# A change to a kernel

A Trainium2 kernel in raw Bass. Each change is traced through the code before it is run; then its result is given, and at the end why.

## The inputs

From the reference program:

~~~python
kernel_name = 'mk_conv_preact_d1_conv_nchw256_r4_664ca6'
_drawn_inputs = setup_inputs
def setup_inputs(seed: int=0):
    np.random.seed(seed)
    _w = jnp.asarray
    def _rec_inputs():
        import jax
        import jax.numpy as jnp
        _gk = jax.random.key(seed)
        x = -0.0003929 + 0.9999 * jax.random.normal(jax.random.fold_in(_gk, 1), (16, 64, 16, 16), jnp.float32)
        return x
    x = _rec_inputs()
    def _L0_conv_setup():
        import jax, jax.numpy as jnp
        import numpy as np
        HEADS = 8
        DIM_HEAD = 16
        DIM = 64
        HIDDEN = HEADS * DIM_HEAD
        EPS = 1e-05
        def group_norm(x, w, b, groups, eps=EPS):
            B, C, H, W = x.shape
            xg = x.reshape(B, groups, C // groups, H, W)
            mu = xg.mean(axis=(2, 3, 4), keepdims=True)
            var = xg.var(axis=(2, 3, 4), keepdims=True)
            xg = (xg - mu) * jax.lax.rsqrt(var + eps)
            x = xg.reshape(B, C, H, W)
            return x * w[None, :, None, None] + b[None, :, None, None]
        key = jax.random.key(seed)
        ks = jax.random.split(key, 4)
        B, H, W = (16, 16, 16)
        x = jax.random.normal(ks[0], (B, DIM, H, W), dtype=jnp.float32)
        qkv_w = jax.random.normal(ks[1], (3 * HIDDEN, DIM), dtype=jnp.float32) * 0.02
        qkv_b = jnp.zeros((3 * HIDDEN,), dtype=jnp.float32)
        out_w = jax.random.normal(ks[2], (DIM, HIDDEN), dtype=jnp.float32) * 0.02
        out_b = jnp.zeros((DIM,), dtype=jnp.float32)
        gn1_w = jnp.ones((DIM,), dtype=jnp.float32)
        gn1_b = jnp.zeros((DIM,), dtype=jnp.float32)
        gn2_w = jnp.ones((DIM,), dtype=jnp.float32)
        gn2_b = jnp.zeros((DIM,), dtype=jnp.float32)
        return {'x': x, 'gn1_w': gn1_w, 'gn1_b': gn1_b, 'qkv_w': qkv_w, 'qkv_b': qkv_b, 'out_w': out_w, 'out_b': out_b, 'gn2_w': gn2_w, 'gn2_b': gn2_b}
    _L0_conv_all = _L0_conv_setup()
    _L0_conv_in = {k: v for k, v in _L0_conv_all.items() if k in ('gn1_w', 'gn1_b', 'qkv_w', 'qkv_b', 'out_w', 'out_b', 'gn2_w', 'gn2_b')}
    del _L0_conv_all
    return {'x': x, 'L0_conv_gn1_w': _L0_conv_in['gn1_w'], 'L0_conv_gn1_b': _L0_conv_in['gn1_b'], 'L0_conv_qkv_w': _L0_conv_in['qkv_w'], 'L0_conv_qkv_b': _L0_conv_in['qkv_b'], 'L0_conv_out_w': _L0_conv_in['out_w'], 'L0_conv_out_b': _L0_conv_in['out_b'], 'L0_conv_gn2_w': _L0_conv_in['gn2_w'], 'L0_conv_gn2_b': _L0_conv_in['gn2_b']}
def setup_inputs(seed=0):
    import zlib
    import numpy as np
    out = dict(_drawn_inputs(seed))
    spreads = {'L0_conv_gn1_w': (1.0, 0.6),
     'L0_conv_gn1_b': (0.0, 0.507),
     'L0_conv_qkv_b': (0.0, 0.1),
     'L0_conv_out_b': (0.0, 0.1),
     'L0_conv_gn2_w': (1.0, 0.2),
     'L0_conv_gn2_b': (0.0, 0.1)}
    factors = {'L0_conv_qkv_w': 3.233}
    for name, (base, spread) in spreads.items():
        noise = np.random.default_rng([zlib.crc32(name.encode()), seed]).standard_normal(out[name].shape)
        drawn = base * np.exp(spread * noise) if base else spread * noise
        out[name] = jnp.asarray(drawn.astype(out[name].dtype))
    for name, factor in factors.items():
        out[name] = (out[name] * factor).astype(out[name].dtype)
    return out
~~~

## The kernel

This version passes the check below. Parts that the changes do not touch are left out, as marked.

~~~python
import numpy as np
import concourse.bass as bass
import concourse.mybir as mybir
from contextlib import ExitStack
F32 = mybir.dt.float32
F32R = mybir.dt.float32r
ALU = mybir.AluOpType
ACT = mybir.ActivationFunctionType
AX = mybir.AxisListType
IMAGES, CHANNELS, SIDE = 16, 64, 16
PIX = SIDE * SIDE
HEADS, DIM = 8, 16
HIDDEN = HEADS * DIM
PAIRS = IMAGES // 2
P = 2 * CHANNELS
CHUNKS = PIX // 128
BLOCKS = 2 * CHUNKS
GROUPS = 32
GROUP_CH = CHANNELS // GROUPS
EPS = 1e-5
QSCALE = DIM ** -0.5
GROUPED = ((0, 1), (1, 4), (4, 8))
LAST = len(GROUPED) - 1
DMA = 16
GN1_W, GN1_B, OUT_B, GN2_W, GN2_B, LOW_ROW, PARAMS = range(7)
TILE = 64
TILES = HIDDEN // TILE
CENTER, AVG_IMAGE, MATRICES = slice(0, P), slice(P, 2 * P), 2 * P + TILE
HEAD_MASK = slice(2 * P, 2 * P + TILE)
Q, KV = slice(0, HIDDEN), slice(HIDDEN, 3 * HIDDEN)
FOLDS = CHANNELS + 1
IMAGE_SIZE = CHANNELS * PIX
EARLY = 2
DIRECT = 4
WARM = (7, 4, 7, 4, 6, 1)
def attention_kernel(nc, x, params, weights, b_qkv, matrices, out):
    ctx = ExitStack()
    with ctx:
        def sb(name, shape, dt=F32):
            return ctx.enter_context(nc.sbuf_tensor(name, shape, dt))
        def sem(name):
            return ctx.enter_context(nc.semaphore(name))
        def bank(name, shape):
            return ctx.enter_context(nc.psum_tensor(name, shape, F32))
        x_sb = sb("x_sb", [P, PAIRS, PIX])
        par_avg = sb("par_avg", [P, PARAMS + P])
        par, avg_group = par_avg[:, 0:PARAMS], par_avg[:, PARAMS:PARAMS + P]
        mats = sb("mats", [P, MATRICES])
        w_all = sb("w_all", [P, 3 * HIDDEN + FOLDS])
        w_f, wo_sb = w_all[:, 0:3 * HIDDEN], w_all[:, 3 * HIDDEN:]
        brow = sb("brow", [P, 3 * HIDDEN])
        bhigh = sb("bhigh", [P, 3 * HIDDEN], F32R)
        bsplit = sb("bsplit", [P, 3 * HIDDEN], F32R)
        ones = sb("ones", [P, 128], F32R)
# ... lines 55 to 57 left out
        dev = sb("dev", [P, PAIRS])
        dev2 = sb("dev2", [P, PAIRS])
        gvar = sb("gvar", [P, PAIRS])
        minus_mean_x = sb("minus_mean_x", [P, PAIRS])
        scaled_mean = sb("scaled_mean", [P, PAIRS])
        pow_in = sb("pow_in", [P, 2, PAIRS])
        rstd = sb("rstd", [P, 2, PAIRS])
        minus_half = sb("minus_half", [P, PAIRS])
        coef_a = sb("coef_a", [P, PAIRS])
        mean_a = sb("mean_a", [P, PAIRS])
        coef_b = sb("coef_b", [P, PAIRS])
# ... lines 69 to 86 left out
        obc = sb("obc", [P, 1])
# ... lines 88 to 97 left out
        kv_ps = [bank(f"kv_ps{u}", [128, 2, CHUNKS, 2, HEADS, DIM]) for u in range(2)]
        q_ps = bank("q_ps", [128, 2, 2, PIX])
        o_ps = [bank(f"o_ps{u}", [128, 512]) for u in range(2)]
        MEAN, VAR = PIX + 2 * TILE, PIX + 2 * TILE + 1
        AVG, OBC = 512 - 2 * PAIRS, 512 - 2 * PAIRS - 1
        gavg_banks = (o_ps[0], o_ps[1], o_ps[1])
        x_in = [sem(f"x_in{n}") for n in range(len(GROUPED))]
        par_in, mats_in, w_in, b_in = (sem(n) for n in ("par_in", "mats_in", "w_in", "b_in"))
        half_ready, b_zero, ones_ready, scales_ready = sem("half_ready"), sem("b_zero"), sem("ones_ready"), sem("scales_ready")
        w_ready, bhigh_ready, b_ready = sem("w_ready"), sem("bhigh_ready"), sem("b_ready")
        wsum_step, wsum_ready = sem("wsum_step"), sem("wsum_ready")
        obc_ready = sem("obc_ready")
        xstat_ready, xmv_ready, gavg_done = sem("xstat_ready"), sem("xmv_ready"), sem("gavg_done")
        dev_ready, dev2_ready, gvar_ready = sem("dev_ready"), sem("dev2_ready"), sem("gvar_ready")
        mean_x_ready, scaled_ready = sem("mean_x_ready"), sem("scaled_ready")
        pow_ready, rstd_ready, mean_a_ready = sem("pow_ready"), sem("rstd_ready"), sem("mean_a_ready")
        pow0_ready, rstd0_ready, mean_r_ready = sem("pow0_ready"), sem("rstd0_ready"), sem("mean_r_ready")
        coef_ready, rest_ready = sem("coef_ready"), sem("rest_ready")
# ... lines 116 to 122 left out
        ctx_done, ctxm_ready, fold_done, fold_ready = (
            sem("ctx_done"), sem("ctxm_ready"), sem("fold_done"), sem("fold_ready"))
# ... lines 125 to 132 left out
        def folded(image):
            return slice(image * FOLDS, (image + 1) * FOLDS)
        def o_of(p):
            if p == PAIRS - 1:
                return kv_ps[(p - 1) % 2][:, 0, :, :, :, :].rearrange("p c t g d -> p (c t g d)")
            return o_ps[p % 2][:]
# ... lines 139 to 146 left out
        def there(p):
            return 0 <= p < PAIRS
        def wait(eng, semaphore, value):
            if value > 0:
                eng.wait_ge(semaphore, value)
        def group_of(p):
            return next(g for g, (a, b) in enumerate(GROUPED) if p < b)
        def of(tensor, p):
            return tensor[:, p:p + 1]
        block = ctx.enter_context(nc.Block())
        @block.sync
        def _(sp):
            x_pair = x.rearrange("(p b) c n -> p (b c) n", b=2)
            o_pair = out.rearrange("(p b) c n -> p (b c) n", b=2)
            for n, (a, b) in enumerate(GROUPED):
                sp.dma_start(x_sb[:, a:b, :], x_pair[a:b].rearrange("p c n -> c p n")).then_inc(x_in[n], DMA)
                if n == 0:
                    sp.dma_start(w_all[:, 0:3 * HIDDEN + CHANNELS], weights).then_inc(w_in, DMA)
            for p in range(PAIRS):
                sp.wait_ge(res_ready, p + 1)
                sp.dma_start(o_pair[p], res[:, p, :]).then_inc(stored, DMA)
            sp.wait_ge(stored, DMA * PAIRS)
        @block.gpsimd
        def _(pool):
            nc.gpsimd.memset(brow[:], 0.0).then_inc(b_zero, 1)
            nc.gpsimd.memset(minus_half[:], -0.5).then_inc(half_ready, 1)
            nc.gpsimd.memset(scales[:].bitcast(F32), QSCALE).then_inc(scales_ready, 1)
            def group_rstd(g):
                a, b = GROUPED[g]
                pool.wait_ge(pow_ready, g + 1)
                nc.gpsimd.tensor_tensor(rstd[:, 1, a:b], pow_in[:, 1, a:b], minus_half[:, a:b],
                                        ALU.pow).then_inc(rstd_ready, 1)
            def residual_rstd():
                pool.wait_ge(pow0_ready, 1)
                nc.gpsimd.tensor_tensor(rstd[:, 0, :], pow_in[:, 0, :], minus_half[:],
                                        ALU.pow).then_inc(rstd0_ready, 1)
            def key_sums(p):
                if not 0 <= p < PAIRS - 1:
                    return
                r = p % 2
                pool.wait_ge(kexp_ready, p + 1)
                wait(pool, tree_step, 3 * p)
                e = ek[:, r, :].rearrange("p (g d) -> p g d", d=DIM)
                nc.gpsimd.tensor_tensor(tree[:], e[:, :, 0:8], e[:, :, 8:16], ALU.add).then_inc(tree_step, 1)
                pool.wait_ge(tree_step, 3 * p + 1)
                nc.gpsimd.tensor_tensor(tree2[:], tree[:, :, 0:4], tree[:, :, 4:8],
                                        ALU.add).then_inc(tree_step, 1)
                pool.wait_ge(tree_step, 3 * p + 2)
                wait(pool, ksum_ready, p)
                nc.gpsimd.tensor_tensor(tree3[:], tree2[:, :, 0:2], tree2[:, :, 2:4],
                                        ALU.add).then_inc(tree_step, 1)
                pool.wait_ge(tree_step, 3 * p + 3)
                wait(pool, rks_ready, p - 1)
                nc.gpsimd.tensor_tensor(ks[:, r, :], tree3[:, :, 0], tree3[:, :, 1],
                                        ALU.add).then_inc(ksum_ready, 1)
            def gn2_scale(p):
                if not there(p):
                    return
                r = p % 2
                pool.wait_ge(ve_ready, p + 1)
                wait(pool, coef_o_ready, p - 1)
                nc.gpsimd.tensor_tensor(orstd[:, r:r + 1], ve[:, r:r + 1], minus_half[:, 0:1],
                                        ALU.pow).then_inc(gn2_ready, 1)
            def residual(p):
                if not there(p):
                    return
                pool.wait_ge(rest_ready, 1)
                shift = of(rest0, p)
                if p < DIRECT:
                    pool.wait_ge(bias_o_ready, p + 1)
                    shift = of(bias_o, p % 2)
                nc.gpsimd.tensor_scalar(skip[:, p, :], x_sb[:, p, :], of(coef_p, p), shift,
                                        ALU.mult, ALU.add).then_inc(skip_ready, 1)
            pool.wait_ge(half_ready, 1)
            group_rstd(0)
            group_rstd(1)
            key_sums(0)
            key_sums(1)
            key_sums(2)
            group_rstd(2)
            residual_rstd()
            for i in range(3, PAIRS - 1):
                gn2_scale(i - 3)
                residual(i - 3)
                key_sums(i)
            gn2_scale(PAIRS - 4)
            for p in range(PAIRS - 4, PAIRS):
# ... lines 234 to 236 left out
        @block.scalar
        def _(act):
            act.dma_start(par_avg[:], params).then_inc(par_in, DMA)
            act.wait_ge(b_zero, 1)
            act.dma_start(brow[0:97:32, :], b_qkv).then_inc(b_in, DMA)
            act.dma_start(mats[:], matrices).then_inc(mats_in, DMA)
            act.preload_act_table(ACT.Exp)
            def bias_high():
                act.wait_ge(b_in, DMA)
                nc.scalar.activation(bhigh[:], brow[:], ACT.Copy).then_inc(bhigh_ready, 1)
            def affine(p):
                if not EARLY <= p < PAIRS:
                    return
                act.wait_ge(coef_ready, group_of(p) + 1)
                for image in range(2):
                    wait(act, kv_done[image], p - 1)
                    wait(act, q_done[image], p - 1)
                nc.scalar.activation(xn[:, p % 2, :], x_sb[:, p, :], ACT.Identity, bias=of(coef_b, p),
                                     scale=of(coef_a, p)).then_inc(xn_ready[p % 2], 1)
            def key_exp(p):
                if not there(p):
                    return
                r = p % 2
                act.wait_ge(ksub_ready, p + 1)
                nc.scalar.activation(ek[:, r, :], ek[:, r, :], ACT.Exp).then_inc(kexp_ready, 1)
            def query_exp(p):
                if not there(p):
                    return
                r = p % 2
                act.wait_ge(qmax_ready, p + 1)
                wait(act, out_done, p - 2)
                wait(act, rq_ready, p - 2)
                for image in range(2):
                    last = nc.scalar.activation(eq[:, p % 3, image, :], q_ps[:, image, 0, :], ACT.Exp,
                                                bias=nqmax[:, r, image:image + 1],
                                                accum_out=qs[:, p % 3, image:image + 1])
                last.then_inc(qexp_ready, 1)
# ... lines 274 to 284 left out
            def squares(p):
                if not there(p):
                    return
                r = p % 2
                act.wait_ge(out_done, p + 1)
                act.wait_ge(nb_ready, p + 1)
                wait(act, var_done, p - 1)
                nc.scalar.activation(osq[:, r, :], o_of(p)[:, 0:PIX], ACT.Square, bias=of(nb, r),
                                     accum_out=of(ssq, r)).then_inc(ssq_ready, 1)
            def centred(p):
# ... lines 295 to 297 left out
                if p - 2 >= DIRECT:
                    act.wait_ge(res_ready, p - 1)
                nc.scalar.activation(oc[:, r, :], o_of(p)[:, 0:PIX], ACT.Identity,
                                     bias=of(nb, r)).then_inc(oc_ready, 1)
            bias_high()
            key_exp(0)
            query_exp(0)
            for i in range(1, PAIRS - 1):
                affine(i + 1)
                fold_copy(i - 2)
                key_exp(i)
                squares(i - 2)
                centred(i - 2)
                query_exp(i)
            key_exp(PAIRS - 1)
# ... lines 313 to 323 left out
        def _(pe):
            def warm_up(count, to):
                for n in range(count):
                    nc.tensor.matmul(to, ones[:], ones[:].unsqueeze(1).broadcast_to([P, 4, 128]),
                                     start=True, stop=True, skip_group_check=True)
            def group_average(g):
                a, b = GROUPED[g]
                pe.wait_ge(xmv_ready, g + 1)
                if g == 2:
                    pe.wait_ge(pow_ready, 2)
                    pe.wait_ge(obc_ready, 1)
                ins = nc.tensor.matmul(gavg_banks[g][:, AVG:AVG + 2 * (b - a)], avg_group,
                                       xmv[:, a:b, :], start=True, stop=True, skip_group_check=True)
                if g == 1:
                    pe.wait_ge(mats_in, DMA)
                    ins = nc.tensor.matmul(gavg_banks[g][:, OBC:OBC + 1], mats[:, CENTER],
                                           par[:, OUT_B:OUT_B + 1], start=True, stop=True,
                                           skip_group_check=True)
                ins.then_inc(gavg_done, 1)
            def bias(p):
                r = p % 2
                wait(pe, vs_ready, p - 1)
                pe.wait_ge(b_ready, 1)
                for image in range(2):
                    nc.tensor.matmul(kv_ps[r][:, image, :, :, :, :], ones[rows(image), :],
                                     bsplit[rows(image), KV].unsqueeze(1).broadcast_to(
                                         [CHANNELS, CHUNKS, 2 * HIDDEN]),
                                     start=True, stop=False, skip_group_check=True)
            def keys_values(p):
                if not there(p):
                    return
                r = p % 2
                pe.wait_ge(xn_ready[r], p // 2 + 1)
                for chunk in range(CHUNKS):
                    for image in range(2):
# ... lines 359 to 364 left out
            def queries(p):
# ... lines 366 to 370 left out
                pe.wait_ge(w_ready, 1)
                pe.wait_ge(scales_ready, 1)
                for image in range(2):
                    nc.tensor.matmul(q_ps[:, image, 0, :], bsplit[rows(image), Q], scales[rows(image), 0:PIX],
# ... lines 375 to 378 left out
            def context(p):
                if not there(p):
                    return
                r = p % 2
                pe.wait_ge(vs_ready, p + 1)
                if p < PAIRS - 1:
                    if p - 2 < DIRECT:
                        wait(pe, res_ready, p - 1)
                    else:
                        pe.wait_ge(ve_ready, p - 1)
                if p < 2:
                    pe.wait_ge(pow_ready, 2 * p + 1)
                for image in range(2):
                    for chunk in range(CHUNKS):
                        for t in range(TILES):
                            part = slice(t * TILE, (t + 1) * TILE)
# ... lines 395 to 401 left out
            def folds(p):
                if not there(p):
                    return
                pe.wait_ge(ctxm_ready, p + 1)
                wait(pe, wsum_ready, 1)
                for image in range(2):
                    for t in range(TILES):
                        part = slice(t * TILE, (t + 1) * TILE)
                        nc.tensor.matmul(o_of(p)[part, folded(image)], ctxm[part, image, :], wo_sb[part, :],
                                         start=(image == 0), stop=True,
                                         skip_group_check=True).then_inc(fold_done, 1)
            def means(p):
                if not there(p):
                    return
                r = p % 2
                pe.wait_ge(fold_ready, p + 1)
                for image in range(2):
                    nc.tensor.matmul(o_of(p)[rows(image), MEAN:MEAN + 1],
                                           qs[:, p % 3, image:image + 1].broadcast_to([HIDDEN, CHANNELS]),
                                           fold[:, r, image, CHANNELS:FOLDS], start=True, stop=True,
                                           skip_group_check=True)
            def outputs(p):
                if not there(p):
                    return
                r = p % 2
                pe.wait_ge(fold_ready, p + 1)
                pe.wait_ge(qexp_ready, p + 1)
                for image in range(2):
                    ins = nc.tensor.matmul(o_of(p)[rows(image), 0:PIX], fold[:, r, image, 0:CHANNELS],
                                           eq[:, p % 3, image, :], start=True, stop=True, skip_group_check=True)
                ins.then_inc(out_done, 1)
            def variance(p):
                if not there(p):
                    return
                r = p % 2
                pe.wait_ge(ssq_ready, p + 1)
                if p < DIRECT:
                    pass
                elif p < PAIRS - 3:
                    pe.wait_ge(oc_ready, p - DIRECT + 1)
                elif p < PAIRS - 1:
                    pe.wait_ge(qexp_ready, PAIRS)
                else:
                    pe.wait_ge(vs_ready, PAIRS)
                nc.tensor.matmul(var_of(p), mats[:, AVG_IMAGE], of(ssq, r),
                                 start=True, stop=True, skip_group_check=True).then_inc(var_done, 1)
            early = kv_ps[1][:, 0, :, :, :, :]
            pe.wait_ge(ones_ready, 1)
            warm_up(WARM[0], early)
            pe.wait_ge(par_in, DMA)
            group_average(0)
            warm_up(WARM[1], early)
            bias(0)
            pe.wait_ge(w_in, DMA)
            keys_values(0)
            group_average(1)
            queries(0)
            warm_up(WARM[2], early)
            bias(1)
            keys_values(1)
            queries(1)
            warm_up(WARM[3], o_ps[0][:])
            for i in range(1, PAIRS - 1):
                folds(i - 2)
                if i > 1:
                    queries(i)
                means(i - 2)
                outputs(i - 2)
                bias(i + 1)
                keys_values(i + 1)
                variance(i - 2)
                if i == 1:
                    group_average(2)
                context(i - 1)
            folds(PAIRS - 3)
            queries(PAIRS - 1)
            pe.wait_ge(ve_ready, PAIRS - 3)
            warm_up(WARM[4], o_of(PAIRS - 2))
            context(PAIRS - 2)
            means(PAIRS - 3)
            outputs(PAIRS - 3)
            warm_up(WARM[5], kv_ps[0][:, 1, :, :, :, :])
            context(PAIRS - 1)
            folds(PAIRS - 2)
            variance(PAIRS - 3)
# ... lines 487 to 492 left out
            variance(PAIRS - 1)
        @block.vector
        def _(dve):
            nc.vector.memset(ones[:].bitcast(F32), 1.0).then_inc(ones_ready, 1)
            def raw_stats(p):
                dve.wait_ge(x_in[group_of(p)], DMA)
                nc.vector.bn_stats(xstat[:, p, :], x_sb[:, p, :]).then_inc(xstat_ready, 1)
            def channel_moments(g):
                a, b = GROUPED[g]
                for p in range(a, b):
                    dve.wait_ge(xstat_ready, p + 1)
                    ins = nc.vector.bn_aggr(xmv[:, p, :], xstat[:, p, :])
                ins.then_inc(xmv_ready, 1)
            def group_variance(g):
                a, b = GROUPED[g]
                avg = gavg_banks[g][:, AVG:AVG + 2 * (b - a)].rearrange("p (a t) -> p a t", t=2)
                dve.wait_ge(gavg_done, g + 1)
                nc.vector.tensor_tensor(dev[:, a:b], xmv[:, a:b, 0], avg[:, :, 0],
                                        ALU.subtract).then_inc(dev_ready, 1)
                nc.vector.tensor_scalar(minus_mean_x[:, a:b], avg[:, :, 0], -1.0, None,
                                        ALU.mult).then_inc(mean_x_ready, 1)
                dve.wait_ge(dev_ready, g + 1)
                if b - a == 1:
                    nc.vector.tensor_scalar(gvar[:, a:b], dev[:, a:b], dev[:, a:b], avg[:, 0, 1:2], ALU.mult,
                                            ALU.add).then_inc(gvar_ready, 1)
                else:
                    nc.vector.tensor_tensor(dev2[:, a:b], dev[:, a:b], dev[:, a:b],
                                            ALU.mult).then_inc(dev2_ready, 1)
                    dve.wait_ge(dev2_ready, g)
                    nc.vector.tensor_tensor(gvar[:, a:b], dev2[:, a:b], avg[:, :, 1],
                                            ALU.add).then_inc(gvar_ready, 1)
                dve.wait_ge(gvar_ready, g + 1)
                nc.vector.tensor_scalar(pow_in[:, 1, a:b], gvar[:, a:b], 1.0 + EPS, EPS * EPS,
                                        ALU.mult, ALU.add).then_inc(pow_ready, 1)
                dve.wait_ge(mean_x_ready, g + 1)
                dve.wait_ge(par_in, DMA)
                nc.vector.tensor_scalar(scaled_mean[:, a:b], minus_mean_x[:, a:b], par[:, GN1_W:GN1_W + 1],
                                        None, ALU.mult).then_inc(scaled_ready, 1)
            def group_coefficients(g):
                a, b = GROUPED[g]
                dve.wait_ge(rstd_ready, g + 1)
                dve.wait_ge(scaled_ready, g + 1)
                if b - a == 1:
                    nc.vector.tensor_scalar(coef_a[:, a:b], rstd[:, 1, a:b], par[:, GN1_W:GN1_W + 1], None,
                                            ALU.mult)
                    nc.vector.tensor_scalar(coef_b[:, a:b], rstd[:, 1, a:b], scaled_mean[:, a:b],
                                            par[:, GN1_B:GN1_B + 1], ALU.mult,
                                            ALU.add).then_inc(coef_ready, 1)
                else:
                    nc.vector.tensor_tensor(mean_a[:, a:b], rstd[:, 1, a:b], scaled_mean[:, a:b],
                                            ALU.mult).then_inc(mean_a_ready, 1)
                    nc.vector.tensor_scalar(coef_a[:, a:b], rstd[:, 1, a:b], par[:, GN1_W:GN1_W + 1], None,
                                            ALU.mult)
                    dve.wait_ge(mean_a_ready, g)
                    nc.vector.tensor_scalar(coef_b[:, a:b], mean_a[:, a:b], par[:, GN1_B:GN1_B + 1], None,
                                            ALU.add).then_inc(coef_ready, 1)
            def residual_variance():
                nc.vector.tensor_scalar(pow_in[:, 0, :], gvar[:], EPS, None, ALU.add).then_inc(pow0_ready, 1)
            def residual_coefficients():
                dve.wait_ge(rstd0_ready, 1)
                nc.vector.tensor_tensor(mean_r[:], rstd[:, 0, :], minus_mean_x[:],
                                        ALU.mult).then_inc(mean_r_ready, 1)
                nc.vector.tensor_scalar(coef_p[:], rstd[:, 0, :], 1.0, None, ALU.add)
                dve.wait_ge(mean_r_ready, 1)
                nc.vector.tensor_scalar(rest0[:], mean_r[:], par[:, GN2_B:GN2_B + 1], None,
                                        ALU.add).then_inc(rest_ready, 1)
            def affine(p):
                dve.wait_ge(coef_ready, group_of(p) + 1)
                nc.vector.tensor_scalar(xn[:, p, :], x_sb[:, p, :], of(coef_a, p), of(coef_b, p), ALU.mult,
                                        ALU.add).then_inc(xn_ready[p], 1)
            def prepare_weights():
                dve.wait_ge(w_in, DMA)
                nc.vector.tensor_scalar(w_f[:, Q], w_f[:, Q], QSCALE, None, ALU.mult).then_inc(w_ready, 1)
            def sum_output_weights():
                nc.vector.tensor_reduce(wo_sb[:, CHANNELS:FOLDS], wo_sb[:, 0:CHANNELS], AX.X,
                                        ALU.add).then_inc(wsum_step, 1)
            def mean_output_weights():
                dve.wait_ge(wsum_step, 1)
                nc.vector.tensor_scalar(wo_sb[:, CHANNELS:FOLDS], wo_sb[:, CHANNELS:FOLDS], 1.0 / IMAGE_SIZE,
                                        None, ALU.mult).then_inc(wsum_ready, 1)
            def prepare_bias():
                dve.wait_ge(bhigh_ready, 1)
                nc.vector.scalar_tensor_tensor(out=bsplit[:], in0=bhigh[:].bitcast(F32),
                                               scalar=par[:, LOW_ROW:LOW_ROW + 1], in1=brow[:],
                                               op0=ALU.mult, op1=ALU.add).then_inc(b_ready, 1)
# ... lines 578 to 584 left out
            def key_max(p):
                if not there(p):
                    return
                for image in range(2):
                    dve.wait_ge(kv_done[image], p + 1)
                wait(dve, ksub_ready, p)
                nc.vector.tensor_reduce(kmx[:], half_of(p, 0), AX.X, ALU.max).then_inc(kmax_ready, 1)
            def key_shift(p):
                if not there(p):
                    return
                r = p % 2
                dve.wait_ge(kmax_ready, p + 1)
                wait(dve, ctx_done, TILES * (p - 1))
                nc.vector.tensor_tensor(per_head(ek[:, r, :]), half_of(p, 0), spread(kmx[:]),
                                        ALU.subtract).then_inc(ksub_ready, 1)
            def query_max(p):
                if not there(p):
                    return
                for image in range(2):
                    dve.wait_ge(q_done[image], p + 1)
                wait(dve, qexp_ready, p - 1)
                nc.vector.tensor_reduce(nqmax[:, p % 2, :], q_ps[:, :, 0, :], AX.X, ALU.max,
                                        negate=True).then_inc(qmax_ready, 1)
            def key_norm(p):
                if not there(p):
                    return
                dve.wait_ge(ksum_ready, p + 1)
                wait(dve, vs_ready, p)
                nc.vector.reciprocal(rks[:], ks[:, p % 2, :]).then_inc(rks_ready, 1)
# ... lines 614 to 619 left out
            def scale_values(p):
                if not there(p):
                    return
                r = p % 2
                dve.wait_ge(rks_ready, p + 1)
                wait(dve, ctx_done, TILES * (p - 1))
                nc.vector.tensor_tensor(per_head(vs[:, r, :]), half_of(p, 1), spread(rks[:]),
                                        ALU.mult).then_inc(vs_ready, 1)
            def query_norm(p):
                if not there(p):
                    return
                r = p % 2
                dve.wait_ge(qexp_ready, p + 1)
                wait(dve, fold_ready, p - 1)
                nc.vector.reciprocal(rq[:, r, :], qs[:, p % 3, :]).then_inc(rq_ready, 1)
            def mask_context(p):
                if not there(p):
                    return
                r = p % 2
                dve.wait_ge(ctx_done, TILES * (p + 1))
                wait(dve, fold_done, 2 * TILES * p)
                nc.vector.tensor_tensor(ctxm[:], context_of(p),
                                        mats[:, HEAD_MASK].unsqueeze(1).broadcast_to([P, 2, TILE]),
                                        ALU.mult).then_inc(ctxm_ready, 1)
            def output_bias():
                dve.wait_ge(gavg_done, 2)
                nc.vector.tensor_copy(obc[:], gavg_banks[1][:, OBC:OBC + 1]).then_inc(obc_ready, 1)
            def minus_mean(p):
                if not there(p):
                    return
                r = p % 2
                wait(dve, obc_ready, 1)
                dve.wait_ge(out_done, p + 1)
                if p - 2 < DIRECT:
# ... lines 654 to 659 left out
            def variance_eps(p):
                if not there(p):
                    return
                r = p % 2
                dve.wait_ge(var_done, p + 1)
                wait(dve, gn2_ready, p - 1)
                nc.vector.tensor_scalar(of(ve, r), var_of(p), 1.0 / PIX, EPS, ALU.mult,
                                        ALU.add).then_inc(ve_ready, 1)
            def output_scale(p):
# ... lines 669 to 674 left out
                if p < DIRECT:
# ... lines 676 to 678 left out
                    nc.vector.tensor_scalar(of(bias_o, r), of(coef_o, r), of(nb, r), of(rest0, p), ALU.mult,
                                            ALU.add).then_inc(bias_o_ready, 1)
            def finish(p):
                if not there(p):
                    return
# ... lines 684 to 691 left out
                nc.vector.scalar_tensor_tensor(out=res[:, p, :], in0=centre, scalar=of(coef_o, r),
                                               in1=skip[:, p, :], op0=ALU.mult,
                                               op1=ALU.add).then_inc(res_ready, 1)
            raw_stats(0)
            channel_moments(0)
            group_variance(0)
            prepare_bias()
            group_coefficients(0)
            affine(0)
            for p in range(1, 4):
                raw_stats(p)
            channel_moments(1)
            prepare_weights()
            key_max(0)
            group_variance(1)
            key_shift(0)
            group_coefficients(1)
            affine(1)
            query_max(0)
            output_bias()
            sum_output_weights()
            raw_stats(4)
            mean_output_weights()
            key_max(1)
            key_shift(1)
            key_norm(0)
            scale_values(0)
            query_max(1)
            for p in range(5, PAIRS):
                raw_stats(p)
            channel_moments(2)
            query_norm(0)
            for i in range(2, PAIRS - 1):
                key_max(i)
                variance_eps(i - 3)
                mask_context(i - 2)
                if i == 3:
                    group_coefficients(2)
                    residual_coefficients()
                key_shift(i)
                output_scale(i - 3)
                key_norm(i - 1)
                scale_values(i - 1)
                finish(i - 3)
                minus_mean(i - 2)
                query_max(i)
                query_norm(i - 1)
                if i == 2:
                    group_variance(2)
                    residual_variance()
            key_max(PAIRS - 1)
            variance_eps(PAIRS - 4)
            mask_context(PAIRS - 3)
            key_shift(PAIRS - 1)
            query_max(PAIRS - 1)
            key_norm(PAIRS - 2)
# ... lines 748 to 769 left out
def kernel(**inputs):
    import concourse.bacc as bacc
    from concourse.bass_utils import run_bass_kernel_spmd
    arr = {k: np.ascontiguousarray(v) for k, v in inputs.items()}
# ... lines 774 to 780 left out
    matrices = np.concatenate([np.eye(P) - image, image, heads], axis=1).astype(np.float32)
    data = {
        "x": arr["x"].reshape(IMAGES, CHANNELS, PIX),
        "params": np.concatenate([params, group.astype(np.float32)], axis=1),
        "weights": np.concatenate([np.concatenate([arr["L0_conv_qkv_w"].T] * 2), arr["L0_conv_out_w"].T], axis=1),
        "b_qkv": np.stack([arr["L0_conv_qkv_b"]] * 4),
        "matrices": matrices,
    }
    nc = bacc.Bacc("TRN2", target_bir_lowering=False, num_devices=1)
    args = [nc.dram_tensor(n + "_dram", a.shape, mybir.dt.from_np(a.dtype), kind="ExternalInput").ap()
            for n, a in data.items()]
    out = nc.dram_tensor("out_dram", (IMAGES, CHANNELS, PIX), F32, kind="ExternalOutput").ap()
# ... lines 793 to 796 left out
~~~

## The check

Each version is built for the chip and then run in the instruction-level simulator with its race detector on. The run must end, and the outputs must be finite and agree with the reference within bounds. A version can fail by a data race, a semaphore race, a deadlock, NaN or inf, wrong values, a read of memory that it has not written, or a refusal by the build. The simulator fills memory that was never written with NaN and refuses most reads of bytes that still belong to an earlier tile. The race detector takes semaphore waits and drains, with what follows from them, as order. Queue order serves between TensorE's matmuls and transposes, except in the row-tile case below; on another engine it does not order a compute instruction's write after an earlier compute instruction's read, whatever the distance. It also counts as data races, when nothing orders them, two engines on one PSUM bank and 32-partition quadrant, reads included; two matmuls from different row tiles of one tiling mode into one bank and quadrant; and two Pool instructions in which different Q7 cores both read or both write the same 16 partitions, the cores being counted from each operand's start partition. A wait on an engine's compute instruction covers its earlier compute instructions. Most reads of SBUF or PSUM bytes last written under another tensor's name are refused, padding included.

## Change 1, to the kernel above

~~~diff
--- before.py
+++ after.py
@@ -19,8 +19,8 @@
 GROUP_CH = CHANNELS // GROUPS
 EPS = 1e-5
 QSCALE = DIM ** -0.5
-GROUPED = ((0, 1), (1, 4), (4, 8))
-LAST = len(GROUPED) - 1
+LOADED = ((0, 1), (1, 2), (2, 4), (4, 8))
+GROUPED = ((0, 2), (2, 4), (4, 8))
 DMA = 16
 GN1_W, GN1_B, OUT_B, GN2_W, GN2_B, LOW_ROW, PARAMS = range(7)
 TILE = 64
@@ -32,7 +32,7 @@
 IMAGE_SIZE = CHANNELS * PIX
 EARLY = 2
 DIRECT = 4
-WARM = (7, 4, 7, 4, 6, 1)
+WARM = (8, 4, 3, 4, 5, 6, 1)
 def attention_kernel(nc, x, params, weights, b_qkv, matrices, out):
     ctx = ExitStack()
     with ctx:
@@ -101,9 +101,9 @@
         MEAN, VAR = PIX + 2 * TILE, PIX + 2 * TILE + 1
         AVG, OBC = 512 - 2 * PAIRS, 512 - 2 * PAIRS - 1
         gavg_banks = (o_ps[0], o_ps[1], o_ps[1])
-        x_in = [sem(f"x_in{n}") for n in range(len(GROUPED))]
+        x_in = [sem(f"x_in{n}") for n in range(len(LOADED))]
         par_in, mats_in, w_in, b_in = (sem(n) for n in ("par_in", "mats_in", "w_in", "b_in"))
-        half_ready, b_zero, ones_ready, scales_ready = sem("half_ready"), sem("b_zero"), sem("ones_ready"), sem("scales_ready")
+        half_ready, ones_ready, scales_ready = sem("half_ready"), sem("ones_ready"), sem("scales_ready")
         w_ready, bhigh_ready, b_ready = sem("w_ready"), sem("bhigh_ready"), sem("b_ready")
         wsum_step, wsum_ready = sem("wsum_step"), sem("wsum_ready")
         obc_ready = sem("obc_ready")
@@ -151,6 +151,8 @@
                 eng.wait_ge(semaphore, value)
         def group_of(p):
             return next(g for g, (a, b) in enumerate(GROUPED) if p < b)
+        def load_of(p):
+            return next(n for n, (a, b) in enumerate(LOADED) if p < b)
         def of(tensor, p):
             return tensor[:, p:p + 1]
         block = ctx.enter_context(nc.Block())
@@ -158,36 +160,45 @@
         def _(sp):
             x_pair = x.rearrange("(p b) c n -> p (b c) n", b=2)
             o_pair = out.rearrange("(p b) c n -> p (b c) n", b=2)
-            for n, (a, b) in enumerate(GROUPED):
+            for n, (a, b) in enumerate(LOADED):
                 sp.dma_start(x_sb[:, a:b, :], x_pair[a:b].rearrange("p c n -> c p n")).then_inc(x_in[n], DMA)
-                if n == 0:
+                if n == 2:
                     sp.dma_start(w_all[:, 0:3 * HIDDEN + CHANNELS], weights).then_inc(w_in, DMA)
+            sp.dma_start(mats[:], matrices).then_inc(mats_in, DMA)
             for p in range(PAIRS):
                 sp.wait_ge(res_ready, p + 1)
                 sp.dma_start(o_pair[p], res[:, p, :]).then_inc(stored, DMA)
             sp.wait_ge(stored, DMA * PAIRS)
         @block.gpsimd
         def _(pool):
-            nc.gpsimd.memset(brow[:], 0.0).then_inc(b_zero, 1)
+            nc.gpsimd.memset(ones[:].bitcast(F32), 1.0).then_inc(ones_ready, 1)
             nc.gpsimd.memset(minus_half[:], -0.5).then_inc(half_ready, 1)
             nc.gpsimd.memset(scales[:].bitcast(F32), QSCALE).then_inc(scales_ready, 1)
+            def first_rstd():
+                a, b = GROUPED[0]
+                pool.wait_ge(pow_ready, 1)
+                nc.gpsimd.tensor_tensor(rstd[:, 1, a:b], pow_in[:, 1, a:b], minus_half[:, a:b],
+                                        ALU.pow).then_inc(rstd_ready, 1)
+            def first_residual_rstd():
+                a, b = GROUPED[0]
+                pool.wait_ge(pow0_ready, 1)
+                nc.gpsimd.tensor_tensor(rstd[:, 0, a:b], pow_in[:, 0, a:b], minus_half[:, a:b],
+                                        ALU.pow).then_inc(rstd0_ready, 1)
             def group_rstd(g):
                 a, b = GROUPED[g]
+                pool.wait_ge(pow0_ready, g + 1)
                 pool.wait_ge(pow_ready, g + 1)
-                nc.gpsimd.tensor_tensor(rstd[:, 1, a:b], pow_in[:, 1, a:b], minus_half[:, a:b],
+                nc.gpsimd.tensor_tensor(rstd[:, :, a:b], pow_in[:, :, a:b],
+                                        minus_half[:, a:b].unsqueeze(1).broadcast_to([P, 2, b - a]),
                                         ALU.pow).then_inc(rstd_ready, 1)
-            def residual_rstd():
-                pool.wait_ge(pow0_ready, 1)
-                nc.gpsimd.tensor_tensor(rstd[:, 0, :], pow_in[:, 0, :], minus_half[:],
-                                        ALU.pow).then_inc(rstd0_ready, 1)
-            def key_sums(p):
-                if not 0 <= p < PAIRS - 1:
-                    return
+            def first_key_sums(p):
                 r = p % 2
                 pool.wait_ge(kexp_ready, p + 1)
                 wait(pool, tree_step, 3 * p)
                 e = ek[:, r, :].rearrange("p (g d) -> p g d", d=DIM)
                 nc.gpsimd.tensor_tensor(tree[:], e[:, :, 0:8], e[:, :, 8:16], ALU.add).then_inc(tree_step, 1)
+            def key_sums(p):
+                r = p % 2
                 pool.wait_ge(tree_step, 3 * p + 1)
                 nc.gpsimd.tensor_tensor(tree2[:], tree[:, :, 0:4], tree[:, :, 4:8],
                                         ALU.add).then_inc(tree_step, 1)
@@ -218,15 +229,16 @@
                 nc.gpsimd.tensor_scalar(skip[:, p, :], x_sb[:, p, :], of(coef_p, p), shift,
                                         ALU.mult, ALU.add).then_inc(skip_ready, 1)
             pool.wait_ge(half_ready, 1)
-            group_rstd(0)
+            first_rstd()
             group_rstd(1)
-            key_sums(0)
-            key_sums(1)
-            key_sums(2)
+            first_residual_rstd()
+            for p in range(3):
+                first_key_sums(p)
+                key_sums(p)
             group_rstd(2)
-            residual_rstd()
             for i in range(3, PAIRS - 1):
                 gn2_scale(i - 3)
+                first_key_sums(i)
                 residual(i - 3)
                 key_sums(i)
             gn2_scale(PAIRS - 4)
@@ -237,9 +249,7 @@
         @block.scalar
         def _(act):
             act.dma_start(par_avg[:], params).then_inc(par_in, DMA)
-            act.wait_ge(b_zero, 1)
-            act.dma_start(brow[0:97:32, :], b_qkv).then_inc(b_in, DMA)
-            act.dma_start(mats[:], matrices).then_inc(mats_in, DMA)
+            act.dma_start(brow[:], b_qkv).then_inc(b_in, DMA)
             act.preload_act_table(ACT.Exp)
             def bias_high():
                 act.wait_ge(b_in, DMA)
@@ -302,10 +312,17 @@
             bias_high()
             key_exp(0)
             query_exp(0)
-            for i in range(1, PAIRS - 1):
-                affine(i + 1)
+            affine(2)
+            key_exp(1)
+            affine(3)
+            query_exp(1)
+            for i in range(2, PAIRS - 1):
                 fold_copy(i - 2)
                 key_exp(i)
+                if i == 3:
+                    affine(4)
+                if i > 2:
+                    affine(i + 2)
                 squares(i - 2)
                 centred(i - 2)
                 query_exp(i)
@@ -331,10 +348,9 @@
                 pe.wait_ge(xmv_ready, g + 1)
                 if g == 2:
                     pe.wait_ge(pow_ready, 2)
-                    pe.wait_ge(obc_ready, 1)
                 ins = nc.tensor.matmul(gavg_banks[g][:, AVG:AVG + 2 * (b - a)], avg_group,
                                        xmv[:, a:b, :], start=True, stop=True, skip_group_check=True)
-                if g == 1:
+                if g == 2:
                     pe.wait_ge(mats_in, DMA)
                     ins = nc.tensor.matmul(gavg_banks[g][:, OBC:OBC + 1], mats[:, CENTER],
                                            par[:, OUT_B:OUT_B + 1], start=True, stop=True,
@@ -388,6 +404,8 @@
                         pe.wait_ge(ve_ready, p - 1)
                 if p < 2:
                     pe.wait_ge(pow_ready, 2 * p + 1)
+                if p == 1:
+                    pe.wait_ge(obc_ready, 1)
                 for image in range(2):
                     for chunk in range(CHUNKS):
                         for t in range(TILES):
@@ -452,35 +470,37 @@
             group_average(0)
             warm_up(WARM[1], early)
             bias(0)
+            group_average(1)
+            warm_up(WARM[2], early)
             pe.wait_ge(w_in, DMA)
             keys_values(0)
-            group_average(1)
-            queries(0)
-            warm_up(WARM[2], early)
             bias(1)
             keys_values(1)
+            queries(0)
+            warm_up(WARM[3], o_ps[0][:])
             queries(1)
-            warm_up(WARM[3], o_ps[0][:])
-            for i in range(1, PAIRS - 1):
+            warm_up(WARM[4], o_ps[0][:])
+            bias(2)
+            keys_values(2)
+            context(0)
+            group_average(2)
+            for i in range(2, PAIRS - 1):
                 folds(i - 2)
-                if i > 1:
-                    queries(i)
+                queries(i)
                 means(i - 2)
                 outputs(i - 2)
                 bias(i + 1)
                 keys_values(i + 1)
+                context(i - 1)
                 variance(i - 2)
-                if i == 1:
-                    group_average(2)
-                context(i - 1)
             folds(PAIRS - 3)
             queries(PAIRS - 1)
             pe.wait_ge(ve_ready, PAIRS - 3)
-            warm_up(WARM[4], o_of(PAIRS - 2))
+            warm_up(WARM[5], o_of(PAIRS - 2))
             context(PAIRS - 2)
             means(PAIRS - 3)
             outputs(PAIRS - 3)
-            warm_up(WARM[5], kv_ps[0][:, 1, :, :, :, :])
+            warm_up(WARM[6], kv_ps[0][:, 1, :, :, :, :])
             context(PAIRS - 1)
             folds(PAIRS - 2)
             variance(PAIRS - 3)
@@ -493,9 +513,8 @@
             variance(PAIRS - 1)
         @block.vector
         def _(dve):
-            nc.vector.memset(ones[:].bitcast(F32), 1.0).then_inc(ones_ready, 1)
             def raw_stats(p):
-                dve.wait_ge(x_in[group_of(p)], DMA)
+                dve.wait_ge(x_in[load_of(p)], DMA)
                 nc.vector.bn_stats(xstat[:, p, :], x_sb[:, p, :]).then_inc(xstat_ready, 1)
             def channel_moments(g):
                 a, b = GROUPED[g]
@@ -512,18 +531,15 @@
                 nc.vector.tensor_scalar(minus_mean_x[:, a:b], avg[:, :, 0], -1.0, None,
                                         ALU.mult).then_inc(mean_x_ready, 1)
                 dve.wait_ge(dev_ready, g + 1)
-                if b - a == 1:
-                    nc.vector.tensor_scalar(gvar[:, a:b], dev[:, a:b], dev[:, a:b], avg[:, 0, 1:2], ALU.mult,
-                                            ALU.add).then_inc(gvar_ready, 1)
-                else:
-                    nc.vector.tensor_tensor(dev2[:, a:b], dev[:, a:b], dev[:, a:b],
-                                            ALU.mult).then_inc(dev2_ready, 1)
-                    dve.wait_ge(dev2_ready, g)
-                    nc.vector.tensor_tensor(gvar[:, a:b], dev2[:, a:b], avg[:, :, 1],
-                                            ALU.add).then_inc(gvar_ready, 1)
+                nc.vector.tensor_tensor(dev2[:, a:b], dev[:, a:b], dev[:, a:b],
+                                        ALU.mult).then_inc(dev2_ready, 1)
+                dve.wait_ge(dev2_ready, g + 1)
+                nc.vector.tensor_tensor(gvar[:, a:b], dev2[:, a:b], avg[:, :, 1],
+                                        ALU.add).then_inc(gvar_ready, 1)
                 dve.wait_ge(gvar_ready, g + 1)
                 nc.vector.tensor_scalar(pow_in[:, 1, a:b], gvar[:, a:b], 1.0 + EPS, EPS * EPS,
                                         ALU.mult, ALU.add).then_inc(pow_ready, 1)
+                nc.vector.tensor_scalar(pow_in[:, 0, a:b], gvar[:, a:b], EPS, None, ALU.add).then_inc(pow0_ready, 1)
                 dve.wait_ge(mean_x_ready, g + 1)
                 dve.wait_ge(par_in, DMA)
                 nc.vector.tensor_scalar(scaled_mean[:, a:b], minus_mean_x[:, a:b], par[:, GN1_W:GN1_W + 1],
@@ -532,24 +548,16 @@
                 a, b = GROUPED[g]
                 dve.wait_ge(rstd_ready, g + 1)
                 dve.wait_ge(scaled_ready, g + 1)
-                if b - a == 1:
-                    nc.vector.tensor_scalar(coef_a[:, a:b], rstd[:, 1, a:b], par[:, GN1_W:GN1_W + 1], None,
-                                            ALU.mult)
-                    nc.vector.tensor_scalar(coef_b[:, a:b], rstd[:, 1, a:b], scaled_mean[:, a:b],
-                                            par[:, GN1_B:GN1_B + 1], ALU.mult,
-                                            ALU.add).then_inc(coef_ready, 1)
-                else:
-                    nc.vector.tensor_tensor(mean_a[:, a:b], rstd[:, 1, a:b], scaled_mean[:, a:b],
-                                            ALU.mult).then_inc(mean_a_ready, 1)
-                    nc.vector.tensor_scalar(coef_a[:, a:b], rstd[:, 1, a:b], par[:, GN1_W:GN1_W + 1], None,
-                                            ALU.mult)
-                    dve.wait_ge(mean_a_ready, g)
-                    nc.vector.tensor_scalar(coef_b[:, a:b], mean_a[:, a:b], par[:, GN1_B:GN1_B + 1], None,
-                                            ALU.add).then_inc(coef_ready, 1)
-            def residual_variance():
-                nc.vector.tensor_scalar(pow_in[:, 0, :], gvar[:], EPS, None, ALU.add).then_inc(pow0_ready, 1)
+                nc.vector.tensor_tensor(mean_a[:, a:b], rstd[:, 1, a:b], scaled_mean[:, a:b],
+                                        ALU.mult).then_inc(mean_a_ready, 1)
+                nc.vector.tensor_scalar(coef_a[:, a:b], rstd[:, 1, a:b], par[:, GN1_W:GN1_W + 1], None,
+                                        ALU.mult)
+                dve.wait_ge(mean_a_ready, g + 1)
+                nc.vector.tensor_scalar(coef_b[:, a:b], mean_a[:, a:b], par[:, GN1_B:GN1_B + 1], None,
+                                        ALU.add).then_inc(coef_ready, 1)
             def residual_coefficients():
                 dve.wait_ge(rstd0_ready, 1)
+                dve.wait_ge(rstd_ready, len(GROUPED))
                 nc.vector.tensor_tensor(mean_r[:], rstd[:, 0, :], minus_mean_x[:],
                                         ALU.mult).then_inc(mean_r_ready, 1)
                 nc.vector.tensor_scalar(coef_p[:], rstd[:, 0, :], 1.0, None, ALU.add)
@@ -636,14 +644,16 @@
                 if not there(p):
                     return
                 r = p % 2
+                if p == 0:
+                    dve.wait_ge(mats_in, DMA)
                 dve.wait_ge(ctx_done, TILES * (p + 1))
                 wait(dve, fold_done, 2 * TILES * p)
                 nc.vector.tensor_tensor(ctxm[:], context_of(p),
                                         mats[:, HEAD_MASK].unsqueeze(1).broadcast_to([P, 2, TILE]),
                                         ALU.mult).then_inc(ctxm_ready, 1)
             def output_bias():
-                dve.wait_ge(gavg_done, 2)
-                nc.vector.tensor_copy(obc[:], gavg_banks[1][:, OBC:OBC + 1]).then_inc(obc_ready, 1)
+                dve.wait_ge(gavg_done, 3)
+                nc.vector.tensor_copy(obc[:], gavg_banks[2][:, OBC:OBC + 1]).then_inc(obc_ready, 1)
             def minus_mean(p):
                 if not there(p):
                     return
@@ -693,55 +703,56 @@
                                                in1=skip[:, p, :], op0=ALU.mult,
                                                op1=ALU.add).then_inc(res_ready, 1)
             raw_stats(0)
+            raw_stats(1)
             channel_moments(0)
+            prepare_bias()
             group_variance(0)
-            prepare_bias()
+            raw_stats(2)
+            raw_stats(3)
+            channel_moments(1)
             group_coefficients(0)
             affine(0)
-            for p in range(1, 4):
-                raw_stats(p)
-            channel_moments(1)
+            affine(1)
+            group_variance(1)
             prepare_weights()
             key_max(0)
-            group_variance(1)
             key_shift(0)
             group_coefficients(1)
-            affine(1)
             query_max(0)
-            output_bias()
-            sum_output_weights()
-            raw_stats(4)
-            mean_output_weights()
             key_max(1)
             key_shift(1)
+            raw_stats(4)
             key_norm(0)
             scale_values(0)
             query_max(1)
             for p in range(5, PAIRS):
                 raw_stats(p)
             channel_moments(2)
+            sum_output_weights()
             query_norm(0)
+            mean_output_weights()
             for i in range(2, PAIRS - 1):
                 key_max(i)
+                mask_context(i - 2)
+                key_shift(i)
                 variance_eps(i - 3)
-                mask_context(i - 2)
                 if i == 3:
                     group_coefficients(2)
-                    residual_coefficients()
-                key_shift(i)
-                output_scale(i - 3)
                 key_norm(i - 1)
                 scale_values(i - 1)
-                finish(i - 3)
-                minus_mean(i - 2)
-                query_max(i)
-                query_norm(i - 1)
                 if i == 2:
                     group_variance(2)
-                    residual_variance()
+                    output_bias()
+                if i == 3:
+                    residual_coefficients()
+                output_scale(i - 3)
+                query_max(i)
+                minus_mean(i - 2)
+                finish(i - 3)
+                query_norm(i - 1)
             key_max(PAIRS - 1)
+            mask_context(PAIRS - 3)
             variance_eps(PAIRS - 4)
-            mask_context(PAIRS - 3)
             key_shift(PAIRS - 1)
             query_max(PAIRS - 1)
             key_norm(PAIRS - 2)
@@ -783,7 +794,7 @@
         "x": arr["x"].reshape(IMAGES, CHANNELS, PIX),
         "params": np.concatenate([params, group.astype(np.float32)], axis=1),
         "weights": np.concatenate([np.concatenate([arr["L0_conv_qkv_w"].T] * 2), arr["L0_conv_out_w"].T], axis=1),
-        "b_qkv": np.stack([arr["L0_conv_qkv_b"]] * 4),
+        "b_qkv": np.where(c[:, None] % 32 == 0, arr["L0_conv_qkv_b"], 0).astype(np.float32),
         "matrices": matrices,
     }
     nc = bacc.Bacc("TRN2", target_bir_lowering=False, num_devices=1)
~~~

### Trace

1. The hunks in order.
   - Constants: `LOADED` is added, `GROUPED` becomes pairs 0-1, 2-3, 4-7, `LAST` goes, and `WARM` has seven entries.
   - Semaphores: `x_in` has four, and `b_zero` is dropped.
   - SP: four x loads, weights after the third, and `mats` moves here.
   - Pool: memset of `ones` instead of `brow`; `first_rstd`, `first_residual_rstd`, a two-row `group_rstd`; `key_sums` is split.
   - ACT: the whole of `brow` is loaded from a 128-row `b_qkv`; `affine` calls are reordered.
   - PE: the OBC matmul moves to group 2; context(1) waits `obc_ready`; the prologue is reordered; context precedes variance.
   - DVE: the `ones` memset leaves; `group_variance` and `group_coefficients` lose the one-pair branch, and `group_variance` now writes `pow_in[:, 0]`; calls are reordered, `prepare_bias` among them.
   - Host: `b_qkv` is zero except at rows where `c % 32 == 0`.

2. Loads. Pairs 0, 1, 2, 4 map through `load_of` to x_in[0], x_in[1], x_in[2], x_in[3], each counted once to 16. `raw_stats(3)` waits x_in[2], which covers 2:4. This closes on `dve.wait_ge(x_in[load_of(p)], DMA)`.

3. `ones` and `brow`. PE waits `ones_ready` before the first `warm_up`, so the Pool memset is ordered. `brow` has a single writer now, the DMA, and `bias_high` waits `b_in`. The bias matmul reads rows 0-63 or 64-127; the host zeros the rows between. The definition of `c` is left out (kernel).

4. Rstd counts. `pow_ready` and `pow0_ready` each reach 1, 2, 3 with groups 0, 1, 2. Pool raises `rstd_ready` to 1 (`first_rstd`), 2 and 3 (`group_rstd`). Row 0 for pairs 0-1 comes from `first_residual_rstd`, row 0 for pairs 2-7 from `group_rstd`. `residual_coefficients` waits rstd0_ready 1 and rstd_ready 3, so all eight columns are written. `mean_a_ready` and `dev2_ready` now rise once in every group, matching `g + 1`. The Pool operands all start at partition 0 and are in SBUF, the broadcast `minus_half` included. No fault here.

5. Bank o_ps[1]. group_average(1) writes columns 496-499. group_average(2) overwrites from 496 after `pe.wait_ge(pow_ready, 2)`, which follows every DVE read of group 1's averages. OBC goes to column 495, and the single increment on the second matmul makes `gavg_done` 3. DVE then runs group_variance(2) and output_bias. context(1) waits pow_ready 3 and obc_ready 1 before touching that bank. Closed by those two waits. For o_ps[0], `warm_up(WARM[3], o_ps[0][:])` comes after keys_values(0), whose xn_ready[0] wait follows group_variance(0) on DVE.

6. Could the prologue deadlock? PE queries(0) needs w_ready, raised by `prepare_weights` before key_max(0). PE bias(2) needs vs_ready 1; DVE reaches scale_values(0) after query_max(0), key_max(1) and key_norm(0), fed by queries(0), keys_values(1) and Pool key_sums(0), all earlier on their queues. keys_values(2) needs ACT affine(2): coef_ready 2, kv_done 1, q_done 1, all available. context(0) then group_average(2) need vs_ready 1 and xmv_ready 3; channel_moments(2) precedes the DVE loop. No cycle in the printed lines; part of queries is left out.

7. Loop trips.
   - i=2: DVE key_max(2), mask_context(0) (mats_in is now waited here), key_shift(2), key_norm(1), scale_values(1), group_variance(2), output_bias. PE context(1) then passes, and variance(0) follows.
   - i=3: Pool gn2_scale(0) needs ve_ready 1, from variance_eps(0) after var_done 1. first_key_sums(3) needs kexp_ready 4, from ACT after fold_copy(1). residual(0) needs rest_ready and bias_o_ready 1, which DVE raises without needing key_sums(3). finish(0) then gives res_ready 1, which context(2) waits for.
   - i=6: context(5) waits res_ready 4, from finish(3) of the same trip, whose inputs come from earlier work. affine(8) returns at once.
   
   The trips close. var_of, minus_mean and output_scale are partly left out and are not judged.

8. The swap at the start of DVE deserves its own look. The new order is raw_stats(0), raw_stats(1), channel_moments(0), `prepare_bias()`, `group_variance(0)`; the old order had `group_variance(0)` first. `prepare_bias` reads `scalar=par[:, LOW_ROW:LOW_ROW + 1]`. `par` is a view of `par_avg`, written by `act.dma_start(par_avg[:], params).then_inc(par_in, DMA)`. Question: which wait orders that read after the DMA?

9. The only DVE wait on that DMA in the opening calls is `dve.wait_ge(par_in, DMA)` inside `group_variance`. In the old order group_variance(0) ran it before `prepare_bias`. In the new order it runs after. Ahead of `prepare_bias` DVE has waited only x_in[0], x_in[1], xstat_ready 1 and 2, and, inside it, bhigh_ready 1.

10. Could order follow indirectly? `bhigh_ready` is raised by ACT's Copy, and ACT waited only `act.wait_ge(b_in, DMA)`. ACT never waits par_in in the printed lines before that. PE does wait par_in, but its result reaches DVE through gavg_done, first waited in group_variance(0), later than the read. x_in comes from SP loads and says nothing about `params`.

11. Could the shared ACT queue order it, `params` having been issued before `brow`? The Trainium skill's DMA page, "DMA: Bandwidth & Descriptors", says completion is not FIFO per issuing engine: a later DMA's semaphore reaching 16 does not show that the earlier one has landed on all its engines; the author's order is the first DMA's own semaphore. With `brow` now spread over 128 partitions both DMAs use all 16 engines. The page does say that each engine's semaphore increment is strongly ordered after its own earlier writes, which could in practice protect this pair on silicon. The check, however, takes semaphore waits and drains as order, and `par_in` is waited by nobody in this chain. So the read of `par[:, LOW_ROW]` and the DMA write of `par_avg` are unordered.

12. Other early readers of `par`: `group_coefficients(0)` and `scaled_mean` come after the par_in wait, and PE's `avg_group` and OUT_B reads follow `pe.wait_ge(par_in, DMA)`. Only `prepare_bias` is exposed.

13. Weighing. Bank reuse, counts and loop order hold in the printed lines. The moved `prepare_bias` lost the par_in wait that stood in front of it. The pair is unordered on every schedule, even if the small `params` load usually lands first and the values come out right. If the load came late, the same fault would show as an unwritten read, but the race should be met first. The forecast is a data race on `par_avg` between the params DMA and the DVE bias split.

Verdict before the run: it fails with a data race (chance of passing: 9 in 100).

### Result

The version passed the check. It also gave the right result on a Trainium2 chip.

## Why change 1 passed

A near version failed with a data race:

~~~text
RaceCondition: Single-core race (core 0)
READ(mats) without proper synchronization with prior op WRITE(mats) that updates mats_in to 16, but this READ only waited on mats_in >= 0. The prior op is SDMA packets on HWDGE queue of SP (qSPDynamicHW) engines 0,1,2,3,4,5,6,7,8,9,10,11,12,13,14,15 (#5 on engine 0).
Prior Instruction I-57 :  SP DMACopy out=[dt.float32@mats_set:[[320, 128], [1, 320]]] in=[dt.float32@matrices_dram_set:[[320, 128], [1, 320]]] queue=qSPDynamicHW mode=Copy oob_is_err=True cce_op=AluOpType.bypass single_packet=False ant_dge_precooked=True  update:S[mats_in]+=16
[cut]
~~~

From that version to this one:

~~~diff
--- before.py
+++ after.py
@@ -320,5 +320,8 @@
                 fold_copy(i - 2)
                 key_exp(i)
-                affine(i + 2)
+                if i == 3:
+                    affine(4)
+                if i > 2:
+                    affine(i + 2)
                 squares(i - 2)
                 centred(i - 2)
@@ -642,4 +645,6 @@
                     return
                 r = p % 2
+                if p == 0:
+                    dve.wait_ge(mats_in, DMA)
                 dve.wait_ge(ctx_done, TILES * (p + 1))
                 wait(dve, fold_done, 2 * TILES * p)
~~~

The easiest place to break was the `mats` read in `mask_context(0)`. Previously PE waited `mats_in` in group 1, and DVE inherited that through `gavg_done` 2 in `group_variance(1)`. The change moves the wait to group 2. PE issues `context(0)` before `group_average(2)`, so `ctx_done` no longer covers the load, and DVE reaches `output_bias` only after `mask_context(0)`. The new `if p == 0: dve.wait_ge(mats_in, DMA)` restores the order; later trips follow it on DVE. Without it the near version failed on READ(mats), having "only waited on mats_in >= 0". The printed part of the message names the SP load but not the reader; in the printed lines `mask_context(0)` is the only one not behind a `mats_in` wait, since PE's reads of `mats` follow its own. The other hunk is a separate repair: with `affine(4)` ahead of `squares(0)`, ACT would wait for coef_ready 3, while DVE reaches `group_coefficients(2)` only after `variance_eps(0)`, which needs `squares(0)`. That is a deadlock, not the reported race.

The suspected `par` read also holds. ACT issues `params`, then `brow`, both over 128 partitions, so likely on the same 16 engines. The deciding rule is the Trainium skill's DMA page: an engine's semaphore increment is strongly ordered and lands after every earlier write of that engine. `b_in` at 16 therefore implies that `params` landed, and `bhigh_ready` carries this to DVE. That the race detector counts this order is likely, inferred from the pass; no message states it. The chip's right result agrees but proves no order by itself.

The trace in hindsight. Step 11 went wrong, and step 13 and the last sentence of step 12, "Only `prepare_bias` is exposed", fall with it. Steps 9 and 10 list the waits correctly; what was missing is what the wait on `b_in` implies. It says "`par_in` is waited by nobody in this chain. So the read of `par[:, LOW_ROW]` and the DMA write of `par_avg` are unordered." It had just stated the strong ordering of each engine's increment, and that both DMAs use all 16 engines, then assumed that the check ignores what this gives. The "not FIFO" warning concerns a later DMA on fewer engines. The diff showed the difference: `brow[0:97:32, :]`, four partitions and so at most 4 engines by the page's rule, became `brow[:]`, 128 partitions. Waiting for all of `b_in` then covers all of `params`.

Step 7 mentions the `mats_in` wait only in passing; no step worked out that the move of the OBC matmul had made it necessary.

To carry over. When a reorder puts a read ahead of the wait on its own load, check whether an awaited later DMA of the same issuing queue uses every engine of the first. When a wait moves to a later step on another engine, find each reader that inherited it.
